# A change to a kernel

A Trainium2 kernel in raw Bass. Each change is traced through the code before it is run; then its result is given, and at the end why.

## The inputs

From the reference program:

~~~python
kernel_name = 'mk_flamingo_gated_d4_seqx_r8_b01a31'
~~~

The reference program's inputs, by name, type and shape:

~~~text
x: float32 [2, 512, 128]
ctx_768: float32 [2, 154, 96]
mask_1x1xSxS2_bk0: bool [1, 1, 512, 154]
g_xattn: float32 [4]
g_ffn: float32 [4]
L0_xattn_Wq: float32 [128, 1024]
L0_xattn_Wk: float32 [96, 1024]
L0_xattn_Wv: float32 [96, 1024]
L0_xattn_Wo: float32 [1024, 128]
L0_xattn_bo: float32 [128]
L0_ffn_weight: float32 [128, 128]
L0_ffn_bias: float32 [128]
L1_xattn_ln_gamma: float32 [128]
L1_xattn_ln_beta: float32 [128]
L1_xattn_Wq: float32 [128, 1024]
L1_xattn_Wkv: float32 [96, 2048]
L1_xattn_Wo: float32 [1024, 128]
L1_xattn_bo: float32 [128]
L1_ffn_sim_matrix: float32 [128, 16]
L1_ffn_gates: float32 [16]
L1_ffn_q_proj: float32 [16, 128, 64]
L1_ffn_k_proj: float32 [16, 128, 64]
L1_ffn_v_proj: float32 [16, 128, 64]
L1_ffn_o_proj: float32 [16, 64, 128]
L2_xattn_Wq: float32 [128, 128]
L2_xattn_Wk: float32 [128, 96]
L2_xattn_Wv: float32 [128, 96]
L2_xattn_Wo: float32 [128, 128]
L2_xattn_bo: float32 [128]
L2_ffn_shared_up: float32 [2, 64, 128]
L2_ffn_shared_down: float32 [2, 128, 64]
L2_ffn_routed_up: float32 [16, 64, 128]
L2_ffn_routed_down: float32 [16, 128, 64]
L2_ffn_router_w: float32 [16, 128]
L3_xattn_w_q: float32 [128, 128]
L3_xattn_b_q: float32 [128]
L3_xattn_w_k: float32 [96, 128]
L3_xattn_b_k: float32 [128]
L3_xattn_w_v: float32 [96, 128]
L3_xattn_b_v: float32 [128]
L3_xattn_w_o: float32 [128, 128]
L3_xattn_b_o: float32 [128]
L3_ffn_W_r: float32 [128, 128]
L3_ffn_W_k: float32 [128, 128]
L3_ffn_W_v: float32 [128, 128]
L3_ffn_mu_r: float32 [128]
L3_ffn_mu_k: float32 [128]
~~~

## The kernel

This version passes the check below. Parts that the changes do not touch are left out, as marked.

~~~python
import numpy as np
import concourse.bass as bass
from concourse import mybir
from concourse.alu_op_type import AluOpType as ALU
F32 = mybir.dt.float32
BF16 = mybir.dt.bfloat16
F16 = mybir.dt.float16
FP8 = mybir.dt.float8e4
U8 = mybir.dt.uint8
ACT = mybir.ActivationFunctionType
AX = mybir.AxisListType
P = 128
B, SEQ, C = 2, 512, 128
TILES = B * SEQ // P
# ... lines 15 to 45 left out
for _g in W128_GROUPS:
    GROUP_AT.append(GROUP_AT[-1] + sum(n for _, n in _g))
# ... lines 48 to 53 left out
def build(nc, x, w128, w96, rows, mask, cf32, cbf, out):
# ... lines 55 to 97 left out
    PT = sb("PT", [P, 2, 5, P])
# ... lines 99 to 125 left out
    bank = [psum[:, i, :] for i in range(8)]
# ... lines 127 to 155 left out
    names = ("warm_ready", "setup_pool", "mask_ready", "tg_ready", "botg_ready", "w8_step", "w8_ready",
             "kv_psum", "kt_sb", "vt_sb", "g_psum", "g_sb", "vo_psum", "vom_sb", "vor_sb", "wom_sb",
             "stats", "mvs", "ves", "rstds", "lnout", "fstats", "fmvs", "fves", "frstds", "flnout", "f0_upd", "f3_upd", "rwt_sb", "xt_psum", "xt_sb", "q_psum", "q_sb",
             "scores", "rawmax", "negmax", "exps", "recips", "probs", "pt_psum", "pt_sb", "pv", "xbias", "xupd",
             "f8", "f8b", "f8t_psum", "f8t_sb", "f0_psum", "f0_16", "f0_b",
             "y_psum", "y_sb", "sq", "sqs", "rns", "lg_psum", "gate", "gate_act", "rw", "rw_ready", "rwt_psum", "rt_psum", "rt_sb", "t3_step",
             "r_psum", "ys_ready", "qkv_psum", "stack", "vt1_sb", "v_psum", "v_sb", "q1_sb", "k1_sb", "cs", "cmax", "cexp", "cnorm", "ct_psum", "ct_sb", "ca_psum", "cr", "adup_ready",
             "at_psum", "at_sb", "o_psum", "sim_sq", "sim_psum", "sim_ve", "sim_pw", "sim_ready", "sg_e", "sg_1", "sg_ready",
             "s3", "max3", "nh3", "nhl3", "mt_psum", "mt_sb", "st_psum", "sr_psum", "ex3", "pv3", "rc3", "o3", "wo3_psum", "up_psum", "gelu_ready", "f3_a", "f3_b", "f3_rk", "f3_r", "f3_relu", "f3_k2", "f3_v", "f3_u")
    S = {n: sem(n) for n in names}
# ... lines 166 to 179 left out
    def dve_f_stats(dve, l, t):
        n = TILES * l + t
        if l == 0:
            dve.wait_ge(S["xupd"], 2 + t + 1)
        else:
            dve.wait_ge(S["xupd"], XUPD[l] + t + 3)
        dve.bn_stats(st6f[:, n % 2, :], X[:, t, :]).then_inc(S["fstats"], 1)
        dve.wait_ge(S["fstats"], n + 1)
        dve.bn_aggr(mvf[:, n % 2, :], st6f[:, n % 2, :]).then_inc(S["fmvs"], 1)
    def pool_f_ln(pool, l, t):
        n = TILES * l + t
        pool.wait_ge(S["fmvs"], n + 1)
        pool.tensor_scalar(vef[:, n % 2, :], mvf[:, n % 2, 1:2], LN_EPS, 1.0, ALU.add, ALU.mult).then_inc(S["fves"], 1)
        pool.wait_ge(S["fves"], n + 1)
        pool.tensor_tensor(rstdf[:, n % 2, :], vef[:, n % 2, :], half[:, :], ALU.pow).then_inc(S["frstds"], 1)
    def dve_f_apply(dve, l, t):
# ... lines 196 to 198 left out
        if k >= 2:
            dve.wait_ge(S["y_psum"], k - 1)
# ... lines 201 to 214 left out
    def pe_pre16(pe):
# ... lines 216 to 246 left out
        def vo_main(p):
# ... lines 248 to 252 left out
            for m in range(2):
                n = 2 * p + m
                for b in range(B):
                    for j in range(2):
                        r = slice(64 * j, 64 * j + 64)
                        mm = pe.matmul(bank[4 + 2 * j][:, (2 * m + b) * C:(2 * m + b + 1) * C], VT[r, n % 4, b, 0:P],
                                       w(f"wo{l}", 128, 128 * (n % HEAD2))[r, :], start=True, stop=True)
            mm.then_inc(S["vo_psum"], 1)
        def vo_rest(p):
# ... lines 262 to 264 left out
            for b in range(B):
                for h in range(4):
                    n, r = 2 * p + h // 2, slice(64 * (h % 2), 64 * (h % 2) + 64)
                    mm = pe.matmul(bank[5 + 2 * (p % 2)][32 * h:32 * h + 32, b * C:(b + 1) * C], VT[r, n % 4, b, P:KPAD],
                                   w(f"wo{l}", 128, 128 * (n % HEAD2))[r, :], start=True, stop=True)
# ... lines 270 to 324 left out
    def dve_setup(dve, part):
# ... lines 326 to 328 left out
        if part == 0:
            dve.wait_ge(in_mask, 16)
            dve.tensor_scalar(maskb[:, :, :], mask_u8[:, :, :], -LOWEST, LOWEST, ALU.mult, ALU.add).then_inc(S["mask_ready"], 1)
        if part == 1:
# ... lines 333 to 340 left out
        if part == 2:
# ... lines 342 to 345 left out
        if part == 3:
# ... lines 347 to 350 left out
        if part == 4:
# ... lines 352 to 546 left out
    def pe_pv(pe, l, t, g):
        u = UNIT0[l] + UNITS[l] * t + g
        a = TILES * l + t
        if g == 0:
            pe.wait_ge(S["xupd"], XUPD[l] + t + 2)
# ... lines 552 to 559 left out
    XUPD = [0, TILES, 2 * TILES + B, 3 * TILES + 2 * B]
    XDONE = {"a1": 2 + 2 * TILES, "f1": 2 + 2 * TILES + B, "a2": 2 + 3 * TILES + B}
    def pool_xbias(pool, l, t):
        n = ln_index(l, t)
        pool.wait_ge(S["lnout"], n + 1)
        if l == 0 and t == 0:
            pool.wait_ge(S["botg_ready"], 4)
        pool.tensor_tensor(X[:, t, :], X[:, t, :], bo_tg[:, l, :], ALU.add).then_inc(S["xbias"], 1)
    def dve_xupd(dve, l, t):
# ... lines 569 to 571 left out
        dve.scalar_tensor_tensor(X[:, t, :], bank[7][:, 0:C], tg[:, l:l + 1], X[:, t, :],
                                 ALU.mult, ALU.add).then_inc(S["xupd"], 1)
# ... lines 574 to 579 left out
    def dve_a_stats(dve, l, t):
        if xready(l, t):
            dve.wait_ge(S["f0_upd"] if l == 1 else S["xupd"], xready(l, t))
# ... lines 583 to 596 left out
    def pool_a(pool, l, t):
# ... lines 598 to 601 left out
        pool_xbias(pool, l, t)
# ... lines 603 to 609 left out
    def act_xT(act, l, t):
# ... lines 611 to 615 left out
        elif a - 2 * TILES >= 2:
            act.wait_ge(S["q_psum"], a - 2 * TILES - 1)
# ... lines 618 to 624 left out
    def pe_q(pe, l, t):
# ... lines 626 to 633 left out
        pe.matmul(qbank(l, t), w(f"wq{l}"), xT[:, t % 2, :], start=True, stop=True).then_inc(S["q_psum"], 1)
    def act_q(act, l, t):
# ... lines 636 to 638 left out
        act.wait_ge(S["q_psum"], q + 1)
# ... lines 640 to 717 left out
    def gate(eng, kind, l, b, i):
# ... lines 719 to 725 left out
        if kind == "dve":
            for part, when in enumerate(at["a"]):
                if i == when:
                    dve_gate1a(eng, b, part)
# ... lines 730 to 740 left out
    def ahead(eng, kind, l, i):
# ... lines 742 to 744 left out
        if kind == "dve" and tile(0) is not None:
            dve_f_stats(eng, l, tile(0))
        if kind == "pool" and tile(0) is not None:
            pool_f_ln(eng, l, tile(0))
# ... lines 749 to 813 left out
    def pe_y(pe, l, t):
        k = TILES * (l - 1) + t
        pe.wait_ge(S["flnout"], TILES * l + t + 1)
        bank6(pe, "y_sb", k + 1)
        pe.transpose(bank[6][:, 0:P], xf[:, t % 2, :], ident).then_inc(S["y_psum"], 1)
    def act_y(act, l, t):
        k = TILES * (l - 1) + t
        b, i = divmod(t, TPB)
        act.wait_ge(S["y_psum"], k + 1)
        act.activation(YT[:, b, 1 + i * P:1 + (i + 1) * P], bank[6][:, 0:P], ACT.Copy).then_inc(S["y_sb"], 1)
# ... lines 824 to 830 left out
    def pe_logits(pe, l, b):
# ... lines 832 to 835 left out
        pe.wait_ge(S["y_sb"], TILES * (l - 1) + TPB * (b + 1))
# ... lines 837 to 910 left out
    def dve_gate1a(dve, b, part):
        link = gate_links(dve, 13 * b + (0, 3, 6)[part])
        lg, _, rp, fb, hard = (gt[i][:, :, :] for i in range(5))
        if part == 0:
# ... lines 915 to 921 left out
        if part == 1:
# ... lines 923 to 929 left out
        if part == 2:
# ... lines 931 to 957 left out
    def first2(eng, kind, o):
# ... lines 959 to 963 left out
        elif kind == "pool":
            if 10 <= o <= 13:
                pool_xbias(eng, 2, o - 10)
# ... lines 967 to 1176 left out
    def dve_xupd_batch(dve, b, gate, src=5):
        dve.scalar_tensor_tensor(X[:, TPB * b:TPB * (b + 1), :], bank[src][:, :].rearrange("p (t c) -> p t c", t=TPB),
                                 tg[:, gate:gate + 1], X[:, TPB * b:TPB * (b + 1), :], ALU.mult, ALU.add).then_inc(S["xupd"], 1)
# ... lines 1180 to 1186 left out
    def dve_gate2b(dve, b, part):
        m = 2 + b
        link = gate_links(dve, 26 + 6 * b + (2, 4)[part])
        if part == 0:
# ... lines 1191 to 1195 left out
        if part == 1:
# ... lines 1197 to 1212 left out
    def a2_tail(eng, kind):
# ... lines 1214 to 1226 left out
        if kind == "dve":
            dve_xupd(eng, 2, 5)
            dve_f_stats(eng, 2, 5)
# ... lines 1230 to 1234 left out
            dve_f_stats(eng, 2, 6)
            dve_f_apply(eng, 2, 5)
            dve_xupd(eng, 2, 7)
            dve_f_stats(eng, 2, 7)
            dve_f_apply(eng, 2, 6)
        if kind == "pool":
            for t in (5, 6, 7):
                pool_f_ln(eng, 2, t)
# ... lines 1243 to 1273 left out
    def pe_f2(pe):
        def up(n):
# ... lines 1276 to 1278 left out
            if k == 0:
                pe.wait_ge(S["y_sb"], TILES + TPB * (b + 1))
            pe.matmul(up_bank[n % 3][:, :], w("up", 128, 128 * k), YT[:, b, 1:], start=True, stop=True).then_inc(S["up_psum"], 1)
        def down(n):
            b, k = divmod(n, NUP)
            if k == 0:
                pe.wait_ge(S["gelu_ready"], n + 1)
                if b:
                    pe.wait_ge(S["xupd"], XDONE["a2"])
# ... lines 1288 to 1308 left out
            f2_side(pe, "pe", n)
            if n == NF2 - 2:
                pe.wait_ge(S["gelu_ready"], NF2 - 1)
                pe_s3(pe, 0, 0)
    def act_f2(act):
        def gelu(n):
            act.wait_ge(S["up_psum"], n + 1)
            if n >= 3:
                if (n - 3) % NUP:
                    act.wait_ge(S["ys_ready"], r2(n - 3) + 1)
                else:
                    act.wait_ge(S["o_psum"], 16 + n - 3 + 1)
            act.activation(up_out[n % 3], up_bank[n % 3][:, :], ACT.Gelu).then_inc(S["gelu_ready"], 1)
        gelu(0)
        gelu(1)
        act_rwT(act, 2)
        for n in range(NF2):
            if n + 2 < NF2:
                gelu(n + 2)
            f2_side(act, "act", n)
    def dve_f2(dve):
        def weigh(n):
            r = r2(n)
            if selected(r):
                dve.wait_ge(S["r_psum"], r - R2 + 1)
            else:
                dve.wait_ge(in_r[r % 6], spread_count(r))
            dve.wait_ge(S["gelu_ready"], n + 1)
            if q2(n) >= 2:
                q = q2(n) - 2
                dve.wait_ge(S["o_psum"], 16 + NUP * (q // 8) + q % 8 + 2)
            dve.tensor_tensor(ys[:, q2(n) % 2, :], up_out[n % 3], rbank(r)[:, :] if selected(r) else spread[r % 6], ALU.mult).then_inc(S["ys_ready"], 1)
        for n in range(NF2):
            if (n + 1) % NUP:
                weigh(n + 1)
            f2_side(dve, "dve", n)
            if n == NF2 - 2:
                dve_max3(dve, 0, 0)
            if (n + 1) % NUP == 0:
                dve.wait_ge(S["o_psum"], 16 + n + 1)
                dve_xupd_batch(dve, n // NUP, 6, src=5 + 2 * (n // NUP))
    nm3 = sb("nm3", [P, 2, 16])
    P3 = VOM[0][:, :, :, :].rearrange("p b h c -> p b (h c)")
    P3R = VOR[0][:, :, :, :].rearrange("p b h c -> p b (h c)")
    nhl = [NR[:, i, :, :].rearrange("p h k -> p (h k)").bitcast(BF16)[:, 0:P] for i in range(2)]
    mT = [NR[:, i, :, :].rearrange("p h k -> p (h k)").bitcast(BF16)[:, P:2 * P] for i in range(2)]
    oT = [PT[:, i, 0, :] for i in range(2)]
    rden = [PT[:, i, 1, :] for i in range(2)]
    row4 = [slice(32 * r, 32 * r + 32) for r in range(4)]
    BASE3 = 2 + XUPD[3]
    HEADS3 = [slice(0, 3), slice(3, 6), slice(6, 8)]
    def s3_bank(t, g):
        return (0, 4, 2)[g] if t == 0 else 0
    def pe_s3(pe, t, g):
        if g == 0:
            pe.wait_ge(S["q_sb"], TILES + t + 1)
        if t == 0 and g == 0:
            pe.wait_ge(S["g_sb"], KV0[4])
        if t:
            pe.wait_ge(S["max3"], 1 if (t, g) == (1, 0) else 3 * t + g)
        if g == 0 and t >= 5:
            pe.wait_ge(S["f3_u"], t - 4)
        n = HEADS3[g].stop - HEADS3[g].start
        for i in range(2):
            r = slice(64 * i, 64 * i + 64)
            mm = pe.matmul(bank[s3_bank(t, g) + i][:, 0:n * KEYS], qT[r, t % 3, :], K3[t // TPB][r, HEADS3[g], :], start=True, stop=True)
        mm.then_inc(S["s3"], 1)
    def dve_max3(dve, t, g):
        dve.wait_ge(S["s3"], 3 * t + g + 1)
        n = HEADS3[g].stop - HEADS3[g].start
        dst = nm3[:, t % 2, :].rearrange("p (i h) -> p i h", i=2)[:, :, HEADS3[g]]
        at = s3_bank(t, g)
        dve.tensor_reduce(dst, psum[:, at:at + 2, 0:n * KEYS].rearrange("p i (h k) -> p i h k", h=n), AX.X, ALU.max,
                          negate=True).then_inc(S["max3"], 1)
    def dve_nhl(dve, t):
        both = nhl[t % 2].rearrange("p (r s h) -> p r s h", r=4, s=2)
        src = nm3[:, t % 2, :].unsqueeze(1).to_broadcast([P, 4, 16])
        dve.wait_ge(S["max3"], 3 * t + 3)
        if t >= 2:
            dve.wait_ge(S["mt_psum"], t - 1)
# ... lines 1389 to 1412 stand in the diff
    def pe_mt(pe, t):
        pe.wait_ge(S["nhl3"], t + 1)
        pe.transpose(mT_psum, nhl[t % 2], identb).then_inc(S["mt_psum"], 1)
    def act_mt(act, t):
        act.wait_ge(S["mt_psum"], t + 1)
        if t >= 2:
            act.wait_ge(S["sr_psum"], t - 1)
        act.activation(mT[t % 2], mT_psum, ACT.Copy).then_inc(S["mt_sb"], 1)
    def pe_xT3(pe, t):
        pe.wait_ge(S["lnout"], ln_index(3, t) + 1)
        pe.transpose(xT3_psum, xn[:, t % 2, :], ident).then_inc(S["xt_psum"], 1)
    def act_xT3(act, t):
        act.wait_ge(S["xt_psum"], 3 * TILES + t + 3)
        if t >= 2:
            act.wait_ge(S["q_psum"], TILES + t - 1)
        act.activation(xT[:, t % 2, :], xT3_psum, ACT.Copy).then_inc(S["xt_sb"], 1)
    def pe_q3(pe, t):
        pe.wait_ge(S["xt_sb"], 3 * TILES + t + 1)
# ... lines 1431 to 1436 stand in the diff
    def pe_st(pe, t):
        pe.wait_ge(S["mt_sb"], t + 1)
        if t == 0:
            pe.wait_ge(S["xupd"], BASE3)
        else:
            pe.wait_ge(S["ex3"], 3 * t)
        for j in range(4):
            for r in range(4):
                pe.matmul(bank[2 + r][:, j * P:(j + 1) * P], K3[t // TPB][row4[r], 4 * (r % 2) + j, 0:P], qT[row4[r], t % 3, :], start=True, stop=False)
            for r in range(4):
                mm = pe.matmul(bank[2 + r][:, j * P:(j + 1) * P], selm[row4[r], j * P:(j + 1) * P], mT[t % 2][row4[r], :], start=False, stop=True)
        mm.then_inc(S["st_psum"], 1)
    def pe_sr(pe, t):
        pe.wait_ge(S["ex3"], 3 * t + 2)
        for r in range(4):
            pe.matmul(bank[2 + r][:, 0:P], K3R[t // TPB][row4[r], :], qT[row4[r], t % 3, :], start=True, stop=False)
        for r in range(4):
            mm = pe.matmul(bank[2 + r][:, 0:P], selm[row4[r], 4 * P:5 * P], mT[t % 2][row4[r], :], start=False, stop=True)
        mm.then_inc(S["sr_psum"], 1)
    def act_st(act, t):
        act.wait_ge(S["st_psum"], t + 1)
        if t >= 2:
            act.wait_ge(S["pv3"], 2 * t - 2)
        for i in range(2):
            act.activation(P3[:, t % 2, 8 * i * P:8 * (i + 1) * P], psum[:, 2 + 2 * i:4 + 2 * i, :].rearrange("p b q -> p (b q)"),
                           ACT.Exp).then_inc(S["ex3"], 1)
    def act_sr(act, t):
# ... lines 1464 to 1469 stand in the diff
            if t == 0:
# ... lines 1471 to 1479 stand in the diff
                lhs = V3[b][:, r, j, :] if part == 0 else colmask[:, 32 * j:32 * j + 32]
                pe.matmul(o[row4[r], :], lhs, P3[:, t % 2, (4 * r + j) * P:(4 * r + j + 1) * P], start=(j == 0), stop=False)
        for r in range(4):
            mm = pe.matmul(o[row4[r], :], V3R[b][:, r, :] if part == 0 else remmask, P3R[:, t % 2, r * P:(r + 1) * P], start=False, stop=True)
        mm.then_inc(S["pv3"], 1)
    def dve_rden(dve, t):
        dve.wait_ge(S["pv3"], 2 * t + 1)
        dve.reciprocal(rden[t % 2], bank[7][:, C:2 * C]).then_inc(S["rc3"], 1)
    def dve_o3(dve, t):
        dve.wait_ge(S["pv3"], 2 * t + 2)
# ... lines 1490 to 1499 stand in the diff
        dve.wait_ge(S["wo3_psum"], t + 1)
        dve.wait_ge(S["xbias"], 3 * TILES + t + 1)
        dve.scalar_tensor_tensor(X[:, t, :], bank[5][:, 0:P] if t == LAST else wo3_at, tg[:, 3:4], X[:, t, :], ALU.mult, ALU.add).then_inc(S["xupd"], 1)
    def pool_f3_apply(pool, t):
        n = 3 * TILES + t
        pool.wait_ge(S["frstds"], n + 1)
        pool.wait_ge(S["y_psum"], 2 * TILES + t - 1)
        pool.tensor_scalar(xf[:, n % 2, :], X[:, t, :], mvf[:, n % 2, 0:1], rstdf[:, n % 2, :], ALU.subtract, ALU.mult).then_inc(S["flnout"], 1)
    def dve_f3_apply(dve, t):
        n = 3 * TILES + t
        dve.wait_ge(S["frstds"], n + 1)
        dve.wait_ge(S["y_psum"], 2 * TILES + t - 1)
        dve.tensor_scalar(xf[:, n % 2, :], X[:, t, :], mvf[:, n % 2, 0:1], rstdf[:, n % 2, :], ALU.subtract, ALU.mult).then_inc(S["flnout"], 1)
    def pe_y3(pe, t):
        pe.wait_ge(S["flnout"], 3 * TILES + t + 1)
# ... lines 1515 to 1524 stand in the diff
        b, i = divmod(t, TPB)
        pool.wait_ge(S["y_sb"], 2 * TILES + t + 1)
        if t >= 2:
            pool.wait_ge(S["f3_rk"], t - 1)
        before, now = YT[:, b, i * P:(i + 1) * P], YT[:, b, 1 + i * P:1 + (i + 1) * P]
        step, part = PC[:, t % 2, 0:C], PC[:, t % 2, C:3 * C].rearrange("p (m q) -> p m q", m=2)
        pool.tensor_tensor(step, now, before, ALU.subtract).then_inc(S["f3_a"], 1)
        pool.wait_ge(S["f3_a"], 2 * t + 1)
        pool.tensor_tensor(part, step.unsqueeze(1).to_broadcast([P, 2, C]), mu2.unsqueeze(2).to_broadcast([P, 2, C]), ALU.mult).then_inc(S["f3_a"], 1)
        pool.wait_ge(S["f3_a"], 2 * t + 2)
        pool.tensor_tensor(ys[:, t % 2, 0:2 * C].rearrange("p (m q) -> p m q", m=2), part, before.unsqueeze(1).to_broadcast([P, 2, C]),
                           ALU.add).then_inc(S["f3_b"], 1)
    def dve_f3_mix(dve, t):
# ... lines 1538 to 1557 stand in the diff
        if t >= 2:
            act.wait_ge(S["f3_v"], t - 1)
            act.wait_ge(S["f3_u"], t - 1)
        act.activation(ge[:, t % 2, 0:C], rk_psum(t)[:, 0:C], ACT.Relu).then_inc(S["f3_r"], 1)
        act.activation(PCT[:, t % 2, 0:C], rk_psum(t)[:, C:2 * C], ACT.Tanh, scale=0.5).then_inc(S["f3_relu"], 1)
    def act_f3_square(act, t):
        act.wait_ge(S["f3_r"], t + 1)
        act.activation(ge[:, t % 2, C:2 * C], ge[:, t % 2, 0:C], ACT.Square).then_inc(S["f3_k2"], 1)
    def pe_f3_v(pe, t):
        pe.wait_ge(S["f3_k2"], t + 1)
        pe.wait_ge(S["max3"], 3 * min(t + 5, TILES))
        if t >= 1:
            pe.wait_ge(S["f3_u"], t)
        pe.matmul(bank[4][:, 0:P] if t == LAST else fv3_psum, ge[:, t % 2, C:2 * C], w("wv"), start=True, stop=True).then_inc(S["f3_v"], 1)
    def dve_f3_out(dve, t):
        dve.wait_ge(S["f3_v"], t + 1)
        dve.scalar_tensor_tensor(PCT[:, t % 2, C:2 * C], PCT[:, t % 2, 0:C], 1.0, bank[4][:, 0:P] if t == LAST else fv3_psum, ALU.add, ALU.mult).then_inc(S["f3_u"], 1)
        dve.wait_ge(S["f3_u"], t + 1)
        dve.scalar_tensor_tensor(X[:, t, :], PCT[:, t % 2, C:2 * C], tgh[:, :], X[:, t, :], ALU.mult, ALU.add).then_inc(S["f3_upd"], 1)
    def pe_warm(pe, dst, n):
        for i in range(n):
            pe.matmul(dst, identb, cb_sb[:, 0:512], start=True, stop=True)
    def pe_attention3(pe):
        pe.wait_ge(S["gelu_ready"], NF2)
        pe.wait_ge(S["xupd"], BASE3 - 1)
        pe_s3(pe, 0, 1)
        pe_s3(pe, 0, 2)
        pe_s3(pe, 1, 0)
        pe.wait_ge(S["xupd"], BASE3)
        pe_free1(pe, 1)
        pe_mt(pe, 0)
        pe_warm(pe, bank[7], 2)
        pe_free2(pe, 1)
        pe_xT3(pe, 2)
        pe_st(pe, 0)
        pe_s3(pe, 1, 1)
        pe_q3(pe, 2)
        pe_warm(pe, bank[7], 3)
        pe_s3(pe, 1, 2)
        pe_sr(pe, 0)
        for i in range(2, TILES + 1):
            s3, st, pv, wo, y = tiles(i, i - 1, i - 2, i - 3, i - 4)
            after = i + 1 < TILES
# ... lines 1601 to 1608 stand in the diff
                pe_pv3(pe, i - 2, 1)
            if s3:
                pe_s3(pe, i, 1)
            pe_free2(pe, i)
            if y:
                pe_f3_rk(pe, i - 4)
            if after:
                pe_xT3(pe, i + 1)
            if wo:
                pe_wo3(pe, i - 3)
            if st:
                pe_st(pe, i - 1)
            if s3:
                pe_s3(pe, i, 2)
            if pv:
                pe_pv3(pe, i - 2, 0)
            pe_free3(pe, i)
            if y:
# ... lines 1627 to 1666 stand in the diff
                act_f3(act, i - 4)
            if after:
                act_xT3(act, i + 1)
            if y:
                act_f3_square(act, i - 4)
            if st:
# ... lines 1673 to 1684 stand in the diff
        dve_a_stats(dve, 3, 2)
        dve_max3(dve, 0, 1)
        dve_max3(dve, 0, 2)
        dve_nhl(dve, 0)
        for i in range(1, TILES + 1):
            s3, _, pv, wo, y = tiles(i, i - 1, i - 2, i - 3, i - 4)
            if i + 1 < TILES:
                dve_a_apply(dve, 3, i + 1)
            if s3:
                dve_max3(dve, i, 0)
            if pv:
                dve_rden(dve, i - 2)
            if s3:
                dve_max3(dve, i, 1)
            if wo:
                dve_xupd3(dve, i - 3)
                dve_f_stats(dve, 3, i - 3)
            if i + 2 < TILES:
                dve_a_stats(dve, 3, i + 2)
            if s3:
                dve_max3(dve, i, 2)
# ... lines 1706 to 1741 stand in the diff
        def _(sp):
            def load(i):
                at, to, shift = GROUP_AT[i], GROUP_AT[i + 1], GROUP_SHIFT[i]
                sp.dma_start(w128_sb[:, at + shift:to + shift], w128[:, at:to]).then_inc(in_w[i], 16)
            def load96(i, *spans):
                for lo, n in spans:
                    sp.dma_start(w96_sb[0:CTX, lo:lo + n], w96[:, lo:lo + n]).then_inc(in_96[i], 16)
            k0, v0, k1_, v1_, rest = (W96[n][0] for n in ("wk0", "wv0", "wk1", "wv1", "wk2"))
            def load0(name, sem_, at, to):
                lo = W128[name][0]
                sp.dma_start(w128_sb[:, lo + at:lo + to], w128[:, lo + at:lo + to]).then_inc(sem_, 16)
            load96(0, (0, k0), (v0, 128))
            load96(1, (k0 + 128, 384), (v0 + 128, 384))
            load0("wo0", in_wo0[0], 0, 512)
            sp.dma_start(rows_sb[:, :], rows.to_broadcast([P, NROWS])).then_inc(in_rows, 16)
            load96(2, (k0 + 512, 512), (v0 + 512, 512))
            load0("wqT0", in_wq0[2], 512, 1024)
            load0("wo0", in_wo0[1], 512, 1024)
            load96(3, (k1_, 512), (v1_, 512))
            load(1)
            load96(4, (k1_ + 512, 512), (v1_ + 512, NW96 - v1_ - 512))
            sp.dma_start(w128_sb[:, 0:W128["wqT0"][0]], w128[:, 0:W128["wqT0"][0]]).then_inc(in_w[0], 16)
            sp.dma_start(X[:, :, :], x.rearrange("b (t p) c -> p (b t) c", p=P)).then_inc(in_x, 16)
            sp.dma_start(cf_sb[:, :], cf32).then_inc(in_c, 16)
            sp.dma_start(cb_sb[:, :], cbf.bitcast(BF16)).then_inc(in_c, 16)
            sp.dma_start(mask_u8[:, :, :], mask.rearrange("(t p) k -> p t k", p=P)).then_inc(in_mask, 16)
            load(3)
            sp.wait_ge(S["g_psum"], 16)
            sp.wait_ge(S["vo_psum"], 16)
            load(2)
            for r in range(R2 + 16):
                if r in (0, NE):
                    sp_rows(sp, r // NE)
                if r in (R2, R2 + 8):
                    sp_rows(sp, 2 + (r - R2) // 8)
                if not selected(r):
                    sp_spread(sp, r)
            done = 0
            for upto in (TPB, TILES - 1, TILES):
                sp.wait_ge(S["f3_upd"], upto)
                sp.dma_start(out.rearrange("b (t p) c -> p (b t) c", p=P)[:, done:upto, :], X[:, done:upto, :]).then_inc(out_done, 16)
                done = upto
            sp.wait_ge(out_done, 16 * 3)
        @block.gpsimd
        def _(pool):
            pool.memset(half[:, :], -0.5)
            pool.memset(half4[:, :], -0.5)
            pool.memset(NR[:, :, :, :], 0.0)
            pool.memset(RW3[:, :, :, :], 0.0)
            pool.memset(YT[:, :, 0:1], 0.0)
            pool.memset(mr[:, :, :], 3e38).then_inc(S["setup_pool"], 1)
            pool.wait_ge(S["setup_pool"], 1)
            attention([0, 1], pool, "pool", -4, 4)
            rest1(pool, "pool")
            pool_pre1_g2(pool)
            for o in range(8, 16):
                first2(pool, "pool", o)
            attention([2], pool, "pool", -1, 1)
            a2_tail(pool, "pool")
            pool_pre1_3(pool)
            for n in range(NF2):
                f2_side(pool, "pool", n)
            pool_attention3(pool)
        @block.scalar
        def _(act):
            k0, q0 = W96["wk0"][0], W128["wqT0"][0]
            act.dma_start(w96_sb[0:CTX, k0:k0 + 128], w96[:, k0:k0 + 128]).then_inc(in_96[0], 16)
            for i, (at, to) in enumerate(((0, 128), (128, 512))):
                act.dma_start(w128_sb[:, q0 + at:q0 + to], w128[:, q0 + at:q0 + to]).then_inc(in_wq0[i], 16)
            act.sem_inc(S["exps"], 2)
            act.sem_inc(S["pt_sb"], 2)
            act_pre16(act)
            attention([0, 1], act, "act", 1, 4)
            for b in range(B):
                act_f1_qkv(act, b)
            f1_second(act, "act")
            attention([2], act, "act", -1, 1)
            a2_tail(act, "act")
            act_f2(act)
            act_attention3(act)
        @block.vector
        def _(dve):
            dve.memset(warm[:, :], 0.0).then_inc(S["warm_ready"], 1)
            dve.sem_inc(S["xupd"], 2)
# ... lines 1826 to 1840 left out
        def _(pe):
# ... lines 1842 to 1918 left out
~~~

## The check

Each version is built for the chip and then run in the instruction-level simulator with its race detector on. The run must end, and the outputs must be finite and agree with the reference within bounds. A version can fail by a data race, a semaphore race, a deadlock, NaN or inf, wrong values, a read of memory that it has not written, or a refusal by the build. The simulator fills memory that was never written with NaN and refuses most reads of bytes that still belong to an earlier tile.

## Change 1, to the kernel above

~~~diff
--- before.py
+++ after.py
@@ -1389,24 +1389,24 @@
         dve.tensor_copy(both[:, :, 0, :], src).then_inc(S["nh3"], 1)
         dve.wait_ge(S["nh3"], t + 1)
         dve.tensor_tensor(both[:, :, 1, :], src, both[:, :, 0, :], ALU.subtract).then_inc(S["nhl3"], 1)
-    y3_psum, mT_psum = bank[6][:, 0:P], bank[6][:, P:P + 64].bitcast(BF16)
+    y3_psum, mT_psum = bank[6][:, P:2 * P], bank[6][:, 0:64].bitcast(BF16)
     rk3_psum, xT3_psum = bank[6][:, 0:2 * P], bank[6][:, 2 * P:3 * P]
     fv3_psum, q3_psum, wo3_at = bank[0][:, 0:P], bank[6][:, 0:P], bank[7][:, 2 * P:3 * P]
     def tiles(*ts):
         return [0 <= t < TILES for t in ts]
-    def end1(i):
-        return (S["mt_psum"], i) if i - 1 < TILES else (S["y_psum"], 2 * TILES + i - 3)
     def end2(i):
         return (S["xt_psum"], 2 + 3 * TILES + i + 2) if i + 1 < TILES else (S["f3_rk"], i - 3)
+    def end3(i):
+        return (S["y_psum"], 2 * TILES + i - 2) if i >= 3 else (S["q_psum"], TILES + i + 2)
     def pe_free1(pe, i):
         pe.wait_ge(S["q_sb"], TILES + min(i + 1, TILES))
+        if i >= 4:
+            pe.wait_ge(S["y_sb"], 2 * TILES + i - 3)
     def pe_free2(pe, i):
         if i == 0:
             pe.wait_ge(S["q_sb"], TILES + 1)
         if 1 <= i <= TILES:
             pe.wait_ge(S["mt_sb"], i)
-        if i >= 4:
-            pe.wait_ge(S["y_sb"], 2 * TILES + i - 3)
     def pe_free3(pe, i):
         if i >= 4:
             pe.wait_ge(S["f3_relu"], i - 3)
@@ -1431,6 +1431,8 @@
         pe.matmul(q3_psum, w("wq3"), xT[:, t % 2, :], start=True, stop=True).then_inc(S["q_psum"], 1)
     def act_q3(act, t):
         act.wait_ge(S["q_psum"], TILES + t + 1)
+        if t >= 2:
+            act.wait_ge(*end3(t - 1))
         if t >= 3:
             act.wait_ge(S["sr_psum"], t - 2)
         act.activation(qT[:, t % 3, :], q3_psum, ACT.Identity, bias=bq_s[:, :], scale=SCALE[3]).then_inc(S["q_sb"], 1)
@@ -1464,6 +1466,8 @@
         act.wait_ge(S["sr_psum"], t + 1)
         act.activation(P3R[:, t % 2, :].rearrange("p (r q) -> p r q", r=4), psum[:, 2:6, 0:P], ACT.Exp).then_inc(S["ex3"], 1)
     LAST = TILES - 1
+    def pv3_at(t, part):
+        return bank[1][:, 0:C] if (t, part) == (LAST, 0) else bank[7][:, part * C:(part + 1) * C]
     def pe_pv3(pe, t, part):
         if part == 1:
             pe.wait_ge(S["ex3"], 3 * t + 3)
@@ -1471,9 +1475,13 @@
                 pe.wait_ge(S["xupd"], BASE3)
             else:
                 pe.wait_ge(S["o3"], t)
+            if t == LAST:
+                pe.wait_ge(S["xupd"], BASE3 + t)
         else:
             pe.wait_ge(S["xupd"], BASE3 + t)
-        o = bank[7][:, part * C:(part + 1) * C]
+            if t == LAST:
+                pe.wait_ge(S["max3"], 3 * TILES)
+        o = pv3_at(t, part)
         b = t // TPB
         for j in range(4):
             for r in range(4):
@@ -1490,10 +1498,10 @@
         dve.wait_ge(S["rc3"], t + 1)
         if t >= 2:
             dve.wait_ge(S["wo3_psum"], t - 1)
-        dve.tensor_tensor(oT[t % 2], bank[7][:, 0:C], rden[t % 2], ALU.mult).then_inc(S["o3"], 1)
+        dve.tensor_tensor(oT[t % 2], pv3_at(t, 0), rden[t % 2], ALU.mult).then_inc(S["o3"], 1)
     def pe_wo3(pe, t):
         pe.wait_ge(S["o3"], t + 1)
-        if t < LAST:
+        if t < LAST - 1:
             pe.wait_ge(S["rc3"], t + 2)
         pe.matmul(bank[5][:, 0:P] if t == LAST else wo3_at, oT[t % 2], w("wo3"), start=True, stop=True).then_inc(S["wo3_psum"], 1)
     def dve_xupd3(dve, t):
@@ -1515,10 +1523,7 @@
         pe.transpose(bank[2][:, 0:P] if t == LAST else y3_psum, xf[:, t % 2, :], ident).then_inc(S["y_psum"], 1)
     def act_y3(act, t):
         b, i = divmod(t, TPB)
-        if t >= LAST - 1:
-            act.wait_ge(S["y_psum"], 2 * TILES + t + 1)
-        else:
-            act.wait_ge(*end1(t + 4))
+        act.wait_ge(S["y_psum"], 2 * TILES + t + 1)
         act.activation(YT[:, b, 1 + i * P:1 + (i + 1) * P], bank[2][:, 0:P] if t == LAST else y3_psum, ACT.Copy).then_inc(S["y_sb"], 1)
     mu2 = w128_sb[:, W128["muR"][0] + GROUP_SHIFT[3]:W128["muR"][0] + GROUP_SHIFT[3] + 2]
     def pool_f3_mix(pool, t):
@@ -1538,20 +1543,21 @@
         b, i = divmod(t, TPB)
         dve.wait_ge(S["y_sb"], 2 * TILES + t + 1)
         dve.wait_ge(S["f3_rk"], t - 1)
+        dve.wait_ge(S["f3_b"], t)
         before, now = YT[:, b, i * P:(i + 1) * P], YT[:, b, 1 + i * P:1 + (i + 1) * P]
         dve.tensor_tensor(PC[:, t % 2, 0:C], now, before, ALU.subtract).then_inc(S["f3_a"], 1)
-        dve.wait_ge(S["f3_a"], 2 * t + 1)
+        dve.wait_ge(S["f3_a"], t + 7)
         for m in range(2):
             last = dve.scalar_tensor_tensor(ys[:, t % 2, m * C:(m + 1) * C], PC[:, t % 2, 0:C], mu2[:, m:m + 1], before, ALU.mult, ALU.add)
         last.then_inc(S["f3_b"], 1)
     def rk_psum(t):
-        return bank[3][:, 0:2 * P] if t == LAST else rk3_psum
+        return bank[3][:, 0:2 * P] if t == LAST else bank[4][:, 0:2 * P] if t == LAST - 2 else rk3_psum
     def pe_f3_rk(pe, t):
         pe.wait_ge(S["f3_b"], t + 1)
         pe.matmul(rk_psum(t)[:, 0:C], w("wk"), ys[:, t % 2, C:2 * C], start=True, stop=True)
         pe.matmul(rk_psum(t)[:, C:2 * C], ys[:, t % 2, 0:C], w("wr"), start=True, stop=True).then_inc(S["f3_rk"], 1)
     def act_f3(act, t):
-        if t >= LAST - 1:
+        if t >= LAST - 2:
             act.wait_ge(S["f3_rk"], t + 1)
         else:
             act.wait_ge(*end2(t + 4))
@@ -1601,8 +1607,6 @@
             if s3:
                 pe_s3(pe, i, 0)
             pe_free1(pe, i)
-            if y:
-                pe_y3(pe, i - 4)
             if st:
                 pe_mt(pe, i - 1)
             if pv:
@@ -1627,40 +1631,33 @@
                 pe_f3_v(pe, i - 4)
             if after:
                 pe_q3(pe, i + 1)
+            if wo:
+                pe_y3(pe, i - 3)
+            if i == TILES:
+                pe_wo3(pe, 6)
             if st:
                 pe_sr(pe, i - 1)
-        i = TILES + 1
-        pe_free1(pe, i)
-        pe_y3(pe, 5)
-        pe_warm(pe, bank[1], 2)
+        pe_warm(pe, bank[1], 1)
         pe_pv3(pe, 7, 1)
-        pe_free2(pe, i)
-        pe_f3_rk(pe, 5)
-        pe_wo3(pe, 6)
         pe_pv3(pe, 7, 0)
-        pe_f3_v(pe, 5)
-        pe_warm(pe, bank[1], 2)
-        pe_free3(pe, i)
         pe_y3(pe, 6)
         pe_wo3(pe, 7)
-        pe_warm(pe, bank[1], 5)
-        pe_free2(pe, i + 1)
+        pe_f3_rk(pe, 5)
+        pe_warm(pe, bank[7], 2)
+        pe_f3_v(pe, 5)
+        pe_warm(pe, bank[7], 2)
+        pe_y3(pe, 7)
         pe_f3_rk(pe, 6)
-        pe_warm(pe, bank[1], 2)
-        pe_y3(pe, 7)
-        pe_warm(pe, bank[1], 2)
+        pe_warm(pe, bank[7], 1)
+        pe_f3_rk(pe, 7)
         pe_f3_v(pe, 6)
-        pe_warm(pe, bank[1], 2)
-        pe_f3_rk(pe, 7)
-        pe_warm(pe, bank[1], 2)
+        pe_warm(pe, bank[7], 2)
         pe_f3_v(pe, 7)
     def act_attention3(act):
         act.activation(table[:, :], half[:, :], ACT.Exp)
-        for i in range(1, TILES + 2):
-            _, st, _, _, y = tiles(i, i - 1, i - 2, i - 3, i - 4)
+        for i in range(1, TILES + 1):
+            _, st, _, wo, y = tiles(i, i - 1, i - 2, i - 3, i - 4)
             after = i + 1 < TILES
-            if y:
-                act_y3(act, i - 4)
             if st:
                 act_mt(act, i - 1)
             if y:
@@ -1673,12 +1670,16 @@
                 act_st(act, i - 1)
             if after:
                 act_q3(act, i + 1)
+            if wo:
+                act_y3(act, i - 3)
             if st:
                 act_sr(act, i - 1)
         act_y3(act, 6)
+        act_f3(act, 5)
+        act_f3_square(act, 5)
+        act_y3(act, 7)
         act_f3(act, 6)
         act_f3_square(act, 6)
-        act_y3(act, 7)
         act_f3(act, 7)
         act_f3_square(act, 7)
     def dve_attention3(dve):
@@ -1706,36 +1707,37 @@
                 dve_nhl(dve, i)
             if pv:
                 dve_o3(dve, i - 2)
+            if i == TILES:
+                dve_xupd3(dve, 6)
+                dve_f_stats(dve, 3, 6)
             if y:
                 dve_f3_out(dve, i - 4)
+        dve_f3_apply(dve, 6)
         dve_rden(dve, 7)
-        dve_xupd3(dve, 6)
-        dve_f_stats(dve, 3, 6)
         dve_o3(dve, 7)
-        dve_f3_apply(dve, 6)
-        dve_f3_out(dve, 5)
         dve_xupd3(dve, 7)
         dve_f_stats(dve, 3, 7)
+        dve_f3_mix(dve, 6)
         dve_f3_apply(dve, 7)
+        dve_f3_out(dve, 5)
         dve_f3_mix(dve, 7)
         dve_f3_out(dve, 6)
         dve_f3_out(dve, 7)
     def pool_attention3(pool):
         pool_ln(pool, ln_index(3, 2))
         for i in range(1, TILES + 1):
-            _, _, _, wo, y = tiles(i, i - 1, i - 2, i - 3, i - 4)
-            if y:
-                pool_f3_mix(pool, i - 4)
-            if i + 1 < TILES:
-                pool_xbias(pool, 3, i + 1)
+            wo = 0 <= i - 3 < TILES
             if wo:
                 pool_f_ln(pool, 3, i - 3)
                 pool_f3_apply(pool, i - 3)
             if i + 2 < TILES:
                 pool_ln(pool, ln_index(3, i + 2))
-        pool_f3_mix(pool, 5)
-        pool_f_ln(pool, 3, 6)
-        pool_f3_mix(pool, 6)
+            if i == TILES:
+                pool_f_ln(pool, 3, 6)
+            if wo:
+                pool_f3_mix(pool, i - 3)
+            if i + 1 < TILES:
+                pool_xbias(pool, 3, i + 1)
         pool_f_ln(pool, 3, 7)
     with nc.Block() as block:
         @block.sync
~~~

### Trace

**1. Hunks, in order.**
- Bank 6 layout: `y3_psum` moves to columns 128:256, `mT_psum` to 0:64. `end1` goes, `end3` comes (`y_psum` or `q_psum`). The `y_sb` wait moves from `pe_free2` to `pe_free1`.
- `act_q3`: extra wait `end3(t - 1)`.
- `pv3_at`: tile 7 part 0 goes to bank 1. `pe_pv3` gains `xupd` and `max3` waits for tile 7.
- `dve_o3` reads `pv3_at(t, 0)`. The `rc3` wait of `pe_wo3` now stops below tile 6.
- `act_y3` waits on `y_psum` only.
- `dve_f3_mix`: new `f3_b` wait, and an `f3_a` threshold of `t + 7`. `rk_psum(5)` goes to bank 4.
- PE, ACT, DVE and Pool are reordered: y3 and its mix run one trip earlier, DVE takes mix 6, and the tails are rebuilt.

**2. Bank 6, middle trip i=5.** PE writes mt(4), rk(1), xT3(6), q3(6), y3(2). ACT reads mt(4), f3(1), xT3(6), q3(6), y3(2).
- mt(4) against rk(1): `pe_free2` waits `mt_sb >= 5`, which is act_mt(4).
- rk(1) then xT3(6): act_f3(1) waits `end2(5)`, `xt_psum >= 33`. The code's count for xT3(6) is 24+6+3 = 33, so ACT starts after both writes.
- Before q3(6), PE waits `f3_relu >= 2` and `xt_sb >= 31`, so both reads are over.
- q3(6) then y3(2): could ACT read q3 while PE writes y3 into the same bank? act_q3(6) waits `end3(5)` = `y_psum >= 19`, and y3(2) makes 16+3 = 19. This is the PSUM page's collision rule, met by semaphore.
- Trip 6 starts with `pe_free1(6)`: `q_sb >= 15` is act_q3(6), and `y_sb >= 19` is act_y3(2). Only then does mt(5) overwrite columns 0:64.

**3. Bank 6, first trips.** act_q3(2) waits `end3(1)` = `q_psum >= 11`, which is q3(2) itself; act_q3(3) gets 12. act_q3(4) waits `end3(3)` = `y_psum >= 17`, y3(0), issued in trip 3. `pe_free1(4)` waits `y_sb >= 17`. No trip from 3 on has an unguarded y3.

**4. Bank 6, trips 7 and 8.** There is no xT3 or q3 here. Trip 7: rk(3), then `f3_relu >= 4`, then y3(4). Trip 8: `y_sb >= 21` is act_y3(4), then mt(7). rk(4) follows `mt_sb >= 8`, and y3(5) follows `f3_relu >= 5`. After it comes y3(6), and `pe_y3` waits only on `flnout >= 31`. Who guarantees that act_y3(5) has left the bank? pe_pv3(7,1) precedes y3(6) on PE and waits `ex3 >= 24`, raised by act_sr(7), which follows act_y3(5) on ACT. The Trainium skill's TensorE page calls the ScalarE queue strict FIFO. rk(6) later overwrites y3(6)'s columns. It waits `f3_b >= 7`, from dve_f3_mix(6), which waited `y_sb >= 23`.

**5. Can the new act_q3 wait close a cycle?** act_q3(i+1) needs y3(i-3), hence `flnout`, pool_f3_apply(i-3), dve_f_stats(i-3), xupd3(i-3) and wo3(i-3). PE reaches wo3(i-3) needing o3(i-3) and rden(i-2). rden needs pv3(i-2,1), which needs act_sr(i-2) from ACT trip i-1. PE's st(i-1) and q3(i+1) need only earlier ACT work. Pool, before f_ln(i-3), holds mix(i-4) and xbias(i). The mix needs act_y3(i-4), in ACT trip i-1; the xbias needs a DVE apply of trip i-1. pool_ln(i+2) needs dve_a_stats(i+2), which comes before anything in DVE trip i+1. Nothing returns to act_q3(i+1).

**6. Bank 7 and bank 1 for tiles 6 and 7.** wo3(6) lost its `rc3 >= 8` wait. The old hazard was rden(7) reading bank 7 during wo3(6). Now wo3(6) waits `o3 >= 7`, so DVE has finished xupd3(5), rden(6) and o3(6). pv3(7,1) waits `xupd >= 37`, which is xupd3(6), the last read of the wo3(6) result. rden(7) needs `pv3 >= 15`, so it starts after wo3(6). pv3(7,0) writes bank 1 while rden(7) may read bank 7: different banks. Bank 1's last reader is max3(7,2); `max3 >= 24` covers it, and pe_f3_v(4) had already waited for it before `pe_warm(pe, bank[1], 1)`. Each quadrant's chain opens with `start=(j == 0)`, so warm data is overwritten. dve_o3(7) reads bank 1 under `pv3 >= 16`. The warms into bank 7 follow wo3(7), which waited `o3 >= 8`, after rden(7).

**7. Other banks in the tail.** wo3(7) to bank 5, rk(5) to bank 4, y3(7) to bank 2 and rk(7) to bank 3 all follow `ex3 >= 24`, the end of act_sr(7)'s read of banks 2 to 5. v(7) rewrites bank 4, where rk(5) lay. It waits `f3_k2 >= 8`, after ACT's f3(5). v(5) and v(6) in bank 0 wait `f3_u >= 5` and `>= 6`.

**8. Shared semaphores.** Pool mixes tiles 0 to 5: `f3_a` reaches 12, `f3_b` 6. DVE mix(6) waits `f3_b >= 6` before its first increment, so all Pool increments come first. Then `f3_a` is 13 = 6+7, and mix(7) makes 14 = 7+7. `flnout`: apply(6) on DVE waits `frstds >= 31`, from Pool's f_ln(6) after apply(5), and PE's y3(5) took `flnout >= 30` before wo3(6), on which DVE's xupd3(6) waited. The order therefore holds without relying on Pool's queue.

**9. Slots.** ys slot 0 under mix(6) was read by rk(4): `f3_rk >= 5`. Slot 1 under mix(7): `f3_rk >= 6`, rk(5). xf slot 0 under apply(6): `y_psum >= 21`, y3(4); slot 1 under apply(7): 22, y3(5). mvf slot 0 under f_stats(6): apply(4) finished before y3(4), which precedes wo3(6). rstdf slot 0 is rewritten by Pool's f_ln(6), which waits `fmvs >= 31` from f_stats(6), so apply(4) has finished here too. For f3(7), `ge` and `PCT` are held by `f3_v >= 6` and `f3_u >= 6`.

**10. Tail run for deadlock.**
- PE: pv(7,1), pv(7,0), y3(6), wo3(7), rk5, v5, y3(7), rk6, rk7, v6, v7.
- DVE: apply6, rden7, o3(7), xupd7, stats7, mix6, apply7, out5, mix7, out6, out7.
- ACT: y3(6), f3(5), sq5, y3(7), f3(6), sq6, f3(7), sq7.
- Pool: f_ln(6), mix(5), f_ln(7).

apply6 needs f_ln(6), which follows stats6 in trip 8. y3(6) releases act_y3(6), then mix6. rk5 needs mix(5), released by act_y3(5). v5 needs sq5 and `f3_u >= 5` from trip 8. y3(7) needs apply7, ahead of out5. mix7 needs out5 (v5 issued), act_y3(7) and rk5. rk7 needs mix7 and not v6. v6 needs sq6 and out5; v7 needs sq7 and out6. Every edge points backwards.

**11. X and output.** xbias(i+1) still follows `lnout`, and xupd3 waits on `xbias` three trips later. Tile 7's comes in Pool trip 6, ahead of xupd3(7). Output DMAs wait `f3_upd` 4, 7 and 8, and out(5), out(6), out(7) run in order.

**12. Weighing.** No fault was found. The riskiest access is y3(6) into bank 6, with no wait on `y_sb` of its own; `pe.wait_ge(S["ex3"], 3 * t + 3)` in pe_pv3(7,1) closes it through ACT's order. The left-out a_stats and ln slot waits are untouched. The forecast is a pass.

Verdict before the run: it passes the check (chance of passing: 90 in 100).

### Result

The version passed the check. It also gave the right result on a Trainium2 chip.

## Why change 1 passed

A near version deadlocked:

~~~text
DeadlockException: Deadlock detected!
simulate(): machine quiescent with 19 timeline(s) still parked — deadlock:
  Core 0: DVE is stuck at I-4021 (TensorScalarPtr, kernel.py:1551): f3_a (Sem235) is 14 and must be >= 15. Everything found on this core that adds to it has run; DVE I-4019 (TensorTensor, kernel.py:1548) is the last in program order.
  Core 0: PE is stuck at I-7319 (Matmult, kernel.py:1557): f3_b (Sem236) is 7 and must be >= 8. DVE I-4022 (TensorScalarPtr, kernel.py:1551) would add 1, but comes 1 instruction after I-4021, where DVE is stuck.
  Core 0: AC
~~~

From that version to this one:

~~~diff
--- before.py
+++ after.py
@@ -1547,5 +1547,5 @@
         before, now = YT[:, b, i * P:(i + 1) * P], YT[:, b, 1 + i * P:1 + (i + 1) * P]
         dve.tensor_tensor(PC[:, t % 2, 0:C], now, before, ALU.subtract).then_inc(S["f3_a"], 1)
-        dve.wait_ge(S["f3_a"], 2 * t + 1)
+        dve.wait_ge(S["f3_a"], t + 7)
         for m in range(2):
             last = dve.scalar_tensor_tensor(ys[:, t % 2, m * C:(m + 1) * C], PC[:, t % 2, 0:C], mu2[:, m:m + 1], before, ALU.mult, ALU.add)
~~~

The easiest place to break is the `f3_a` count when tile 6's mix moves from Pool to DVE. `pool_f3_mix` adds two to `f3_a` per tile. `dve_f3_mix` adds one, because its multiply goes through `scalar_tensor_tensor` and signals only `f3_b`.

Before the change Pool mixed tiles 0 to 6, giving 14, and DVE's tile 7 made 15 = 2·7+1. Now Pool mixes tiles 0 to 5, giving 12. DVE's mix(6) makes 13 and mix(7) makes 14. The line `dve.wait_ge(S["f3_a"], t + 7)` asks for exactly 13 and 14.

The near version kept `2 * t + 1`. At tile 6 this is 13 and is met; at tile 7 it is 15. The message shows this: `f3_a` "is 14 and must be >= 15", with every increment run. PE then waits for `f3_b` 8 at 7, since mix(7)'s last instruction sits behind the stuck one.

The added `dve.wait_ge(S["f3_b"], t)` puts all of Pool's increments before DVE's, so a DVE increment cannot meet one of Pool's own waits on `f3_a` early. The threshold 13 needs all twelve of Pool's increments in any case. What its absence would do is not run.

The rule comes from the code, that a threshold must not exceed the sum of increments in the new split, and the message confirms it.

The trace in hindsight. The forecast was right. Step 8 decided it: it recounted 12 after Pool, then "13 = 6+7" and "14 = 7+7", and used `f3_b >= 6` to order the two engines.

Step 11 is false in "xupd3 waits on `xbias` three trips later". `pool_xbias(pool, 3, i + 1)` runs in trip i and `dve_xupd3(dve, i - 3)` takes that tile in trip i+4, so the gap is four. Tile 6 has three, because `dve_xupd3(dve, 6)` was pulled into trip 8, and tile 7's update runs in the tail after trip 8. The wait on `xbias` holds either way.

The other counts recompute, among them 33, 31 and 19 for bank 6 and 37 for `xupd`. Step 5 rested in part on left-out lines, the bodies of `dve_a_apply` and `pool_ln`, and step 12 took the left-out slot waits as untouched. The trace left no doubt open.

To carry over. When one tile's work moves between engines whose helpers add different amounts to a shared semaphore, sum the increments again for every tile and compare each later threshold, the last tile's included. Check also that a wait orders one engine's increments before the other's.
